# A change to a kernel

A Trainium2 kernel in raw Bass. Each change is traced through the code before it is run; then its result is given, and at the end why.

## The reference

~~~python
import numpy as np
import jax
import jax.numpy as jnp
def _softmax(x, axis=-1):
    return jax.nn.softmax(x, axis=axis)
def _gelu(x):
    return jax.nn.gelu(x, approximate=True)
def _silu(x):
    return jax.nn.silu(x)
def _sigmoid(x):
    return jax.nn.sigmoid(x)
def _layernorm(x, axis=-1, eps=1e-05):
    m = jnp.mean(x, axis=axis, keepdims=True)
    v = jnp.var(x, axis=axis, keepdims=True)
    return (x - m) / jnp.sqrt(v + eps)
def _scatter_add(tgt, idx, src, axis=0):
    return tgt.at[idx].add(src)
def _segment_sum(src, seg, n):
    return jax.ops.segment_sum(src, seg, n)
kernel_name = 'mk_adj_resnorm_d2_adj_r2_86e014'
def setup_inputs(seed: int=0):
    np.random.seed(seed)
    _w = jnp.asarray
    def _rec_inputs():
        import jax
        import jax.numpy as jnp
        _gk = jax.random.key(seed)
        x = -0.0002928 + 1 * jax.random.normal(jax.random.fold_in(_gk, 1), (16, 512, 256), jnp.float32)
        _a = jax.random.bernoulli(jax.random.fold_in(_gk, 2), 0.00390625, (16, 512, 512))
        _a = jnp.logical_or(_a, jnp.swapaxes(_a, -1, -2))
        _a = jnp.logical_or(_a, jnp.eye(512, dtype=bool))
        adj = _a.astype(jnp.int32)
        return (x, adj)
    x, adj = _rec_inputs()
    def _L0_gnn_setup():
        import jax, jax.numpy as jnp
        import numpy as np
        L = 3
        D = 256
        B, N = (8, 512)
        EPS = 1e-05
        def layernorm(x, gamma, beta):
            mu = jnp.mean(x, axis=-1, keepdims=True)
            var = jnp.var(x, axis=-1, keepdims=True)
            return (x - mu) * jax.lax.rsqrt(var + EPS) * gamma + beta
        key = jax.random.key(seed)
        ks = jax.random.split(key, 12)
        s = 1.0 / np.sqrt(D)
        node_features = jax.random.normal(ks[0], (B, N, D), dtype=jnp.float32)
        adjacency_matrix = jax.random.randint(ks[1], (B, N, N), 0, 2, dtype=jnp.int32)
        return {'node_features': node_features, 'adjacency_matrix': adjacency_matrix, 'attn_w': jax.random.normal(ks[2], (L, 2 * D), dtype=jnp.float32) * (1.0 / np.sqrt(2 * D)), 'attn_b': jax.random.normal(ks[3], (L,), dtype=jnp.float32) * 0.01, 'W1': jax.random.normal(ks[4], (L, D, 4 * D), dtype=jnp.float32) * s, 'b1': jnp.zeros((L, 4 * D), dtype=jnp.float32), 'W2': jax.random.normal(ks[5], (L, 4 * D, D), dtype=jnp.float32) * (1.0 / np.sqrt(4 * D)), 'b2': jnp.zeros((L, D), dtype=jnp.float32), 'g1': jnp.ones((L, D), dtype=jnp.float32), 'beta1': jnp.zeros((L, D), dtype=jnp.float32), 'g2': jnp.ones((L, D), dtype=jnp.float32), 'beta2': jnp.zeros((L, D), dtype=jnp.float32)}
    _L0_gnn_all = _L0_gnn_setup()
    _L0_gnn_in = {k: v for k, v in _L0_gnn_all.items() if k in ('attn_w', 'attn_b', 'W1', 'b1', 'W2', 'b2', 'g1', 'beta1', 'g2', 'beta2')}
    del _L0_gnn_all
    def _L1_gnn_setup():
        import jax, jax.numpy as jnp
        import numpy as np
        ALPHA = 0.2
        K_NUM = 16
        NEG_INF = -9000000000000000.0
        key = jax.random.key(seed)
        k1, k2, k3, k4 = jax.random.split(key, 4)
        B, N, F_in, F_out = (4, 1024, 256, 256)
        h = jax.random.normal(k1, (B, N, F_in), dtype=jnp.float32)
        adj = jax.random.randint(k2, (B, N, N), 0, 2, dtype=jnp.int32)
        def xavier(k, shape, gain=1.414):
            fan_in, fan_out = (shape[0], shape[1])
            bound = gain * np.sqrt(6.0 / (fan_in + fan_out))
            return jax.random.uniform(k, shape, jnp.float32, -bound, bound)
        W = xavier(k3, (F_in, F_out))
        a = xavier(k4, (2 * F_out, 1))
        return {'h': h, 'adj': adj, 'W': W, 'a': a}
    _L1_gnn_all = _L1_gnn_setup()
    _L1_gnn_in = {k: v for k, v in _L1_gnn_all.items() if k in ('W', 'a')}
    del _L1_gnn_all
    return {'x': x, 'adj': adj, 'L0_gnn_attn_w': _L0_gnn_in['attn_w'], 'L0_gnn_attn_b': _L0_gnn_in['attn_b'], 'L0_gnn_W1': _L0_gnn_in['W1'], 'L0_gnn_b1': _L0_gnn_in['b1'], 'L0_gnn_W2': _L0_gnn_in['W2'], 'L0_gnn_b2': _L0_gnn_in['b2'], 'L0_gnn_g1': _L0_gnn_in['g1'], 'L0_gnn_beta1': _L0_gnn_in['beta1'], 'L0_gnn_g2': _L0_gnn_in['g2'], 'L0_gnn_beta2': _L0_gnn_in['beta2'], 'L1_gnn_W': _L1_gnn_in['W'], 'L1_gnn_a': _L1_gnn_in['a']}
def reference(x, adj, L0_gnn_attn_w, L0_gnn_attn_b, L0_gnn_W1, L0_gnn_b1, L0_gnn_W2, L0_gnn_b2, L0_gnn_g1, L0_gnn_beta1, L0_gnn_g2, L0_gnn_beta2, L1_gnn_W, L1_gnn_a):
    import jax
    import jax.numpy as jnp
    def _L0_gnn_ref(node_features, adjacency_matrix, attn_w, attn_b, W1, b1, W2, b2, g1, beta1, g2, beta2):
        import jax, jax.numpy as jnp
        import numpy as np
        L = 3
        D = 256
        B, N = (8, 512)
        EPS = 1e-05
        def layernorm(x, gamma, beta):
            mu = jnp.mean(x, axis=-1, keepdims=True)
            var = jnp.var(x, axis=-1, keepdims=True)
            return (x - mu) * jax.lax.rsqrt(var + EPS) * gamma + beta
        n = adjacency_matrix.shape[-1]
        mask = adjacency_matrix.astype(jnp.float32) + jnp.eye(n, dtype=jnp.float32) > 0
        x = node_features
        d = x.shape[-1]
        for l in range(attn_w.shape[0]):
            si = x @ attn_w[l, :d]
            sj = x @ attn_w[l, d:]
            scores = si[:, :, None] + sj[:, None, :] + attn_b[l]
            scores = jnp.where(scores >= 0, scores, 0.2 * scores)
            scores = jnp.where(mask, scores, -jnp.inf)
            attn = jax.nn.softmax(scores, axis=-1)
            agg = jnp.einsum('bij,bjd->bid', attn, x)
            h = layernorm(x + agg, g1[l], beta1[l])
            ff = jax.nn.gelu(h @ W1[l] + b1[l], approximate=False) @ W2[l] + b2[l]
            x = layernorm(h + ff, g2[l], beta2[l])
        return x
    def _L1_gnn_ref(h, adj, W, a):
        import jax, jax.numpy as jnp
        import numpy as np
        ALPHA = 0.2
        K_NUM = 16
        NEG_INF = -9000000000000000.0
        F_out = W.shape[1]
        Wh = jnp.einsum('bnf,fo->bno', h, W)
        a1, a2 = (a[:F_out, 0], a[F_out:, 0])
        e_src = Wh @ a1
        e_dst = Wh @ a2
        e = e_src[:, :, None] + e_dst[:, None, :]
        e = jnp.where(e > 0, e, ALPHA * e)
        e = jnp.where(adj > 0, e, NEG_INF)
        attention = jax.nn.softmax(e, axis=2)
        topk_vals = jax.lax.top_k(attention, K_NUM)[0]
        kth = topk_vals[:, :, -1:]
        attention = jnp.where(attention < kth, 0.0, attention)
        h_prime = jnp.einsum('bij,bjo->bio', attention, Wh)
        return jax.nn.elu(h_prime)
    x = _layernorm(x + _L0_gnn_ref(x, adj, L0_gnn_attn_w, L0_gnn_attn_b, L0_gnn_W1, L0_gnn_b1, L0_gnn_W2, L0_gnn_b2, L0_gnn_g1, L0_gnn_beta1, L0_gnn_g2, L0_gnn_beta2), axis=-1)
    x = _layernorm(x + _L1_gnn_ref(x, adj, L1_gnn_W, L1_gnn_a), axis=-1)
    return x
_drawn_inputs = setup_inputs
def setup_inputs(seed=0):
    import zlib
    import numpy as np
    out = dict(_drawn_inputs(seed))
    spreads = {'L0_gnn_b1': (0.0, 0.1),
     'L0_gnn_b2': (0.0, 0.1),
     'L0_gnn_g1': (1.0, 0.2),
     'L0_gnn_beta1': (0.0, 0.1),
     'L0_gnn_g2': (1.0, 0.2),
     'L0_gnn_beta2': (0.0, 0.1)}
    factors = {'L0_gnn_attn_b': 64.0}
    for name, (base, spread) in spreads.items():
        noise = np.random.default_rng([zlib.crc32(name.encode()), seed]).standard_normal(out[name].shape)
        drawn = base * np.exp(spread * noise) if base else spread * noise
        out[name] = jnp.asarray(drawn.astype(out[name].dtype))
    for name, factor in factors.items():
        out[name] = (out[name] * factor).astype(out[name].dtype)
    return out
~~~

## The kernel

This version passes the check below. Parts that the changes do not touch are left out, as marked.

~~~python
import concourse.bass as bass
from concourse import mybir
from contextlib import ExitStack
B, N, D, F = 16, 512, 256, 1024
FFN_LAYERS = 3
LAST = FFN_LAYERS
LAYERS = FFN_LAYERS + 1
P = 128
NT = N // P
DT = D // P
FT = F // P
EPS = 1e-5
SLOPE = 0.2
MASKED = 9e15
TOP = 16
STREAMS = LAYERS
ORDER = (2, 1, 0, 3)
ROUNDS = B + LAYERS - 1
SLOTS = ROUNDS * LAYERS
HIDDEN = 3
BODY = STREAMS * LAYERS
FIRST_STEP = -3
LOOP_FIRST = (LAYERS - 1) * LAYERS + 2
LOOP_COUNT = (SLOTS - LAYERS * (LAYERS - 1) - 2 - LOOP_FIRST) // BODY
def slot(j):
    if not 0 <= j < SLOTS:
        return None
    layer = ORDER[j % LAYERS]
    b = j // LAYERS - layer
    return (layer, b) if 0 <= b < B else None
def is_ffn(j):
    return slot(j) is not None and slot(j)[0] < FFN_LAYERS
def is_last(j):
    return slot(j) is not None and slot(j)[0] == LAST
def is_skip(j):
    return slot(j) is not None and slot(j)[0] == FFN_LAYERS - 1
def is_first(j):
    return slot(j) is not None and slot(j)[0] == 0
def is_any(j):
    return slot(j) is not None
def before(kind, j):
    return sum(1 for m in range(max(0, min(j, SLOTS))) if kind(m))
def hidden(k, f):
    return (FT * before(is_ffn, k) + f) % HIDDEN
def scores_at(k):
    return 4 if is_last(k + 1) else 6
class Step:
    def __init__(self, k, turn=None):
        self.k, self.turn = k, turn
    def count(self, kind, j, per, extra=0):
        c = per * before(kind, j) + extra
        if self.turn is None:
            return c
        return self.turn * (per * (before(kind, LOOP_FIRST + BODY) - before(kind, LOOP_FIRST))) + c
    def batch(self, j):
        b = slot(j)[1]
        return b if self.turn is None else self.turn * STREAMS + b
def run_steps(engine, step):
    for k in range(FIRST_STEP, LOOP_FIRST):
        step(Step(k))
    with engine.Fori(0, LOOP_COUNT) as turn:
        for k in range(LOOP_FIRST, LOOP_FIRST + BODY):
            step(Step(k, turn))
    for k in range(LOOP_FIRST + LOOP_COUNT * BODY, SLOTS + 1):
        step(Step(k))
def gnn_kernel(nc, x, adj, attn_w, attn_b, W1, b1, W2, b2, g1, beta1, g2, beta2, W, a, out):
    f32, f32r, bf16, i32 = (mybir.dt.float32, mybir.dt.float32r, mybir.dt.bfloat16, mybir.dt.int32)
    ALU = mybir.AluOpType
    ACT = mybir.ActivationFunctionType
# ... lines 70 to 73 left out
    with ctx:
        def sb(name, shape, dt=f32):
            return ctx.enter_context(nc.sbuf_tensor(name, shape, dt))
        def bank(name):
            return ctx.enter_context(nc.psum_tensor(name, [P, 512], f32))
        def sem(name):
            return ctx.enter_context(nc.semaphore(name))
# ... lines 81 to 88 left out
        g1_b = sb("g1_b", [P, FFN_LAYERS, D])
        beta1_b = sb("beta1_b", [P, FFN_LAYERS, D])
        g2_b = sb("g2_b", [P, FFN_LAYERS, D])
        beta2_b = sb("beta2_b", [P, FFN_LAYERS, D])
# ... lines 93 to 97 left out
        feat = [sb(f"feat{q}", [P, NT, D]) for q in range(STREAMS)]
        mask = [sb(f"mask{q}", [P, NT, N], bf16) for q in range(STREAMS)]
        wh = sb("wh", [P, NT, D])
        prob = [sb(f"prob{i}", [P, NT, N]) for i in range(2)]
        small = sb("small", [P, N])
        hid = [sb(f"hid{i}", [P, NT, D]) for i in range(2)]
# ... lines 104 to 115 left out
        stats = {n: sb(f"stats_{n}", [P, NT, 6]) for n in ("att", "fin", "ffn", "skip")}
        mom = {n: sb(f"mom_{n}", [P, NT, 2]) for n in ("att", "fin", "ffn", "skip")}
        veps = {n: sb(f"veps_{n}", [P, NT]) for n in ("att", "fin", "ffn", "skip")}
        rstd = {n: sb(f"rstd_{n}", [P, NT]) for n in ("att", "fin", "ffn", "skip")}
        tb = [bank(f"tb{i}") for i in range(2)]
# ... lines 121 to 142 left out
        xT_out = sem("xT_out")
# ... lines 144 to 151 left out
        xT_copied = sem("xT_copied")
        wh_copied = sem("wh_copied")
        elu_exp = sem("elu_exp")
# ... lines 155 to 159 left out
        elu_in = sem("elu_in")
        ab_read = sem("ab_read")
        last_ab_read = sem("last_ab_read")
        att_var = sem("att_var")
# ... lines 164 to 169 left out
        ffn_norm = sem("ffn_norm")
# ... lines 171 to 179 left out
        skip_rstd = sem("skip_rstd")
        def stream(j):
            return slot(j)[1] % STREAMS
        chunks = []
# ... lines 184 to 192 left out
        def staged(c):
            return hid[c % 2][:, :, :].rearrange("p t d -> p (t d)")
# ... lines 195 to 201 left out
        N_CONSTS = 10
        block = ctx.enter_context(nc.Block())
        @block.sync
        def _(sp):
            for n, (dst, src) in enumerate(load_views()):
                if n:
                    src = src.partition_broadcast(P)
                sp.dma_start(dst, src).then_inc(consts_loaded, 16)
            with nc.allow_non_contiguous_dma(reason="one small load of a bias, turned"):
                sp.dma_start(b1_col[:, :], b1.rearrange("l (f p) -> p (l f)", p=P)).then_inc(consts_loaded, 16)
            for c, (src, hi, lo) in enumerate(chunks):
                if c >= 2:
                    sp.wait_ge(weights_lo, c - 1)
                dst = staged(c)
                if len(src.shape) == 3:
                    dst = dst.rearrange("p (f n) -> p f n", n=D)
                sp.dma_start(dst, src).then_inc(weights_in[c % 2], 16)
            def step(s):
                k = s.k
                j = k + 3
                if is_first(j):
                    if is_last(k):
                        sp.wait_ge(fin_sum, s.count(is_last, k + 1, 1))
                    elif before(is_first, j):
                        sp.wait_ge(dots_done, s.count(is_any, j - 3, 1))
                    sp.dma_start(feat[stream(j)][:, :, :], x_v[s.batch(j)]).then_inc(x_loaded, 16)
                if is_last(k - 1):
                    sp.wait_ge(fin_norm, s.count(is_last, k, 1))
                    sp.dma_start(out_v[s.batch(k - 1)], wh[:, :, :]).then_inc(stored, 16)
            run_steps(sp, step)
            sp.wait_ge(stored, 16 * B)
        @block.gpsimd
        def _(pool):
# ... lines 235 to 241 left out
            pool.wait_ge(consts_loaded, 16 * N_CONSTS)
            def power(kind):
                return g.tensor_tensor(rstd[kind][:, :], veps[kind][:, :], minus_half[:, :], ALU.pow)
            def may_wait():
                g.tensor_tensor(waited[:, :], minus_half[:, :], minus_half[:, :], ALU.mult)
                pool.drain()
            def load_adjacency(s, j):
                if is_first(j):
                    if before(is_any, j - 2):
                        pool.wait_ge(masked_done, s.count(is_any, j - 2, NT))
                        may_wait()
                    g.dma_start(mask[stream(j)][:, :, :], adj_v[s.batch(j)]).then_inc(adj_loaded, 16)
                if is_last(j):
                    pool.wait_ge(masked_done, s.count(is_any, j - 6, NT))
                    may_wait()
                    for t in range(NT):
# ... lines 258 to 277 left out
            def score_sum(s, j, t):
                pool.wait_ge(relu_done, s.count(is_any, j, NT, t + 1))
                p = prob[j % 2][:, t, :]
                g.tensor_tensor(p, p, small[:, :], ALU.add).then_inc(score_made, 1)
            def step(s):
                k = s.k
                if is_ffn(k):
                    l = slot(k)[0]
                    pool.wait_ge(hT_out, s.count(is_ffn, k + 1, DT))
                    h = hid[k % 2][:, :, :]
                    bias = b2_b[:, l:l + 1, :].to_broadcast([P, NT, D])
                    g.tensor_tensor(h, h, bias, ALU.add).then_inc(plus_b2, 1)
                if is_skip(k - 2):
                    pool.wait_ge(skip_var, s.count(is_skip, k - 1, 1))
                    power("skip").then_inc(skip_rstd, 1)
                if is_ffn(k - 1):
                    pool.wait_ge(ffn_var, s.count(is_ffn, k, 1))
                    power("ffn").then_inc(ffn_rstd, 1)
                load_adjacency(s, k + 4)
                if is_skip(k - 1):
                    pool.wait_ge(ffn_norm, s.count(is_ffn, k, 1))
                    may_wait()
                    g.dma_start(feat[stream(k - 1)][:, :, :], x_v[s.batch(k - 1)], accum_op=ALU.add)\
                     .then_inc(skip_added, 16)
                for t in range(NT):
                    masks(s, k + 2, t)
                if is_ffn(k + 1):
                    pool.wait_ge(att_var, s.count(is_ffn, k + 2, 1))
                    power("att").then_inc(att_rstd, 1)
                if is_last(k - 1):
                    pool.wait_ge(fin_var, s.count(is_last, k, 1))
                    power("fin").then_inc(fin_rstd, 1)
                if is_any(k + 2):
                    for t in range(NT):
                        score_sum(s, k + 2, t)
            run_steps(pool, step)
        @block.scalar
        def _(act):
            ac = nc.scalar
            for c, (src, hi, lo) in enumerate(chunks):
                act.wait_ge(weights_in[c % 2], 16 * (c // 2 + 1))
                ac.activation(hi, staged(c), ACT.Copy).then_inc(weights_hi, 1)
            act.wait_ge(consts_loaded, 16 * N_CONSTS)
            def exponentials(s, j, t):
                act.wait_ge(masked_done, s.count(is_any, j, NT, t + 1))
                p = prob[j % 2][:, t, :]
                ac.activation(p, p, ACT.Exp, bias=low[:, j % 2, t:t + 1], scale=-1.0,
                              accum_out=den[:, j % 2, t:t + 1]).then_inc(exp_done, 1)
            def copy_pT(s, j, t):
                if is_last(j):
                    turned, copied, kind, bank = last_pT_out, last_pT_copied, is_last, tb[1]
                else:
                    turned, copied, kind, bank = pT_out, pT_copied, is_ffn, tb[t % 2]
                act.wait_ge(turned, s.count(kind, j, NT, t + 1))
                ac.activation(prob[j % 2][:, t, :], bank[:, :], ACT.Copy).then_inc(copied, 1)
            def source_scores(s, j, t):
                if t == 0:
                    act.wait_ge(sj_out, s.count(is_any, j + 1, 1))
                    if before(is_any, j):
                        act.wait_ge(score_made, s.count(is_any, j, NT))
                    ac.activation(small[:, :], sj[:, :], ACT.Copy, scale=SLOPE).then_inc(small_done, 1)
                    act.wait_ge(small_done, s.count(is_any, j + 1, 1))
                    if is_last(j - 2):
                        act.wait_ge(last_agg_out, s.count(is_last, j - 1, NT))
                ac.activation(prob[j % 2][:, t, :], small[:, :], ACT.Relu, bias=source[:, j % 2, t:t + 1],
                              scale=(1.0 - SLOPE) / SLOPE).then_inc(relu_done, 1)
            def step(s):
                k = s.k
                for f in range(FT):
                    if is_ffn(k):
                        l = slot(k)[0]
                        act.wait_ge(up_out, s.count(is_ffn, k, FT, f + 1))
                        if f >= HIDDEN or before(is_ffn, k):
                            act.wait_ge(down_out, s.count(is_ffn, k, FT, f + 1 - HIDDEN))
                        if f >= 2 or before(is_ffn, k):
                            act.wait_ge(gl_done, s.count(is_ffn, k, FT, f - 1))
                        b, i = b1_col[:, l * FT + f:l * FT + f + 1], hidden(k, f)
                        ac.activation(gh[:, i, :], fb[f % 2][:, :], ACT.Gelu, bias=b)
                        ac.activation(gf[:, f % 2, :], fb[f % 2][:, :], ACT.Gelu, bias=b).then_inc(gelu_done, 1)
                    if is_any(k + 1) and f == 1 and not is_last(k):
                        for t in range(NT):
                            exponentials(s, k + 1, t)
                    if is_last(k - 1) and f == 1:
                        act.wait_ge(elu_in, s.count(is_last, k, 1))
                        ac.activation(wh[:, :, :], wh[:, :, :], ACT.Exp).then_inc(elu_exp, 1)
                    j = k + 2
                    if f == 1 and is_last(j):
                        if before(is_last, j):
                            act.wait_ge(stored, s.count(is_last, j, 16))
                        for h in range(2):
                            act.wait_ge(wh_out, s.count(is_last, j, 2, h + 1))
                            rows = wh[:, 2 * h:2 * h + 2, :].rearrange("p t d -> p (t d)")
                            ac.activation(rows, ab[h][:, :], ACT.Copy).then_inc(wh_copied, 1)
                    if is_ffn(k + 1):
                        if f == 1:
                            copy_pT(s, k + 1, 0)
                            copy_pT(s, k + 1, 1)
                        if f in ((1,) if is_last(k) else (2, 3)):
                            copy_pT(s, k + 1, 2 if is_last(k) else f)
                            if is_last(k):
                                copy_pT(s, k + 1, 3)
                        if f == 6:
                            for d in range(DT):
                                act.wait_ge(hT_out, s.count(is_ffn, k + 1, DT, d + 1))
                                ac.activation(hTh[:, d, :], tb[d][:, :], ACT.Copy).then_inc(hTh_done, 1)
                    if is_last(k) and 2 <= f <= 5:
                        copy_pT(s, k, f - 2)
                    if is_last(k + 1):
                        if is_any(k + 2) and f in (4, 5):
                            source_scores(s, k + 2, 2 * f - 8)
                            source_scores(s, k + 2, 2 * f - 7)
                    else:
                        if is_any(k + 2) and f == 7 and not is_last(k):
                            source_scores(s, k + 2, 0)
                            source_scores(s, k + 2, 1)
                    if f == 0 and is_any(k + 1) and not is_last(k):
                        if is_last(k - 1):
                            source_scores(s, k + 1, 0)
                            source_scores(s, k + 1, 1)
                        source_scores(s, k + 1, 2)
                        source_scores(s, k + 1, 3)
                if is_last(k + 1):
                    if is_any(k + 2):
                        for t in range(NT):
                            exponentials(s, k + 2, t)
                j = k + 3
                if is_last(j):
                    for d in range(DT):
                        act.wait_ge(xT_out, s.count(is_last, j, DT, d + 1))
                        ac.activation(prob[j % 2][:, d, :], tb[d][:, :], ACT.Copy).then_inc(xT_copied, 1)
            run_steps(act, step)
        @block.vector
        def _(dve):
            v = nc.vector
            for c, (src, hi, lo) in enumerate(chunks):
                dve.wait_ge(weights_hi, c + 1)
                v.tensor_tensor(lo, staged(c), hi.bitcast(f32), ALU.subtract).then_inc(weights_lo, 1)
            dve.wait_ge(consts_loaded, 16 * N_CONSTS)
            def moments(kind, rows, done):
                dve.drain()
                for t in range(NT):
                    v.bn_aggr(mom[kind][:, t, :], stats[kind][:, t, :])
                dve.drain()
                v.tensor_scalar(veps[kind][:, :], mom[kind][:, :, 1], EPS, None, ALU.add).then_inc(done, 1)
            def variance(kind, rows, done):
                dve.drain()
                for t in range(NT):
                    v.bn_stats(stats[kind][:, t, :], rows[:, t, :])
                moments(kind, rows, done)
            def centre(kind, rows, gamma):
                for t in range(NT):
                    v.scalar_tensor_tensor(out=rows[:, t, :], in0=rows[:, t, :], scalar=mom[kind][:, t, 0:1],
                                           in1=gamma, op0=ALU.subtract, op1=ALU.mult)
                dve.drain()
            def scale(kind, rows, dst, beta, done):
                for t in range(NT):
                    last = v.scalar_tensor_tensor(out=dst[:, t, :], in0=rows[:, t, :], scalar=rstd[kind][:, t:t + 1],
                                                  in1=beta, op0=ALU.mult, op1=ALU.add)
                last.then_inc(done, 1)
            def normalise(kind, rows, dst, done):
                for t in range(NT):
                    last = v.tensor_scalar(dst[:, t, :], rows[:, t, :], mom[kind][:, t, 0:1],
                                           rstd[kind][:, t:t + 1], ALU.subtract, ALU.mult)
                last.then_inc(done, 1)
            def cut(s, j, t):
                p, rest = prob[j % 2][:, t, :], ab[1][:, :]
                dve.wait_ge(exp_done, s.count(is_any, j, NT, t + 1))
                v.tensor_copy(carrier[:, 0, t:t + 1], minus_half[:, t:t + 1])
                v.max(top[:, t % 2, 0:8], p)
                dve.drain()
                v.match_replace(rest, top[:, t % 2, 0:8], p, -1.0)
                dve.drain()
                v.max(top[:, t % 2, 8:16], rest)
                dve.drain()
                v.scalar_tensor_tensor(out=p, in0=p, scalar=top[:, t % 2, TOP - 1:TOP], in1=p,
                                       op0=ALU.is_ge, op1=ALU.mult).then_inc(cut_done, 1)
            def masked_scores(s, j, t):
                dve.wait_ge(score_made, s.count(is_any, j, NT, t + 1))
                if t == 0:
                    dve.wait_ge(mask_made, s.count(is_first, j + 1, NT))
                    if before(is_last, j + 1):
                        dve.wait_ge(diag_made, s.count(is_last, j + 1, NT))
                v.tensor_copy(carrier[:, 1, t:t + 1], minus_half[:, t:t + 1])
                p = prob[j % 2][:, t, :]
                v.tensor_tensor_reduce(out=p, in0=p, in1=mask[stream(j)][:, t, :], scale=-1.0, scalar=3e38, op0=ALU.add,
                                       op1=ALU.min, accum_out=low[:, j % 2, t:t + 1]).then_inc(masked_done, 1)
            def dots(s, j, n):
                l = slot(j)[0]
                if l == LAST:
                    rows, vec = wh, a_b[:, n, :]
                    dve.wait_ge(wh_copied, s.count(is_last, j + 1, 2))
                else:
                    rows, vec = feat[stream(j)], attn_b_w[:, l, n, :]
                    if l == 0:
                        dve.wait_ge(x_loaded, s.count(is_first, j + 1, 16))
                for t in range(NT):
                    if is_last(j - 2):
                        products = hid[j % 2][:, t, :]
                    else:
                        products = prob[j % 2][:, 2 * n + t // 2, t % 2 * D:(t % 2 + 1) * D]
                    v.tensor_tensor_reduce(out=products, in0=rows[:, t, :], in1=vec, scale=1.0, scalar=0.0, op0=ALU.mult,
                                           op1=ALU.add, accum_out=dot[:, j % 2, n, t:t + 1])
                if n == 1 or is_last(j - 2):
                    dve.drain()
                if n == 1:
                    bias = 0.0 if l == LAST else attn_bias[:, l:l + 1]
                    v.tensor_scalar(source[:, j % 2, :], dot[:, j % 2, 0, :], bias, 1.0 - SLOPE,
                                    ALU.add, ALU.mult).then_inc(dots_done, 1)
            def attended(s, j, h):
                q, rows = stream(j), hid[j % 2]
                if h == 0:
                    dve.drain()
                    dve.wait_ge(exp_done, s.count(is_any, j + 1, NT))
                    v.reciprocal(rden[:, :], den[:, j % 2, :])
                    dve.drain()
                if is_last(j):
                    dve.wait_ge(last_agg_out, s.count(is_last, j, NT, 2 * h + 2))
                else:
                    dve.wait_ge(agg_out, s.count(is_ffn, j, NT, 2 * h + 2))
                for t in (2 * h, 2 * h + 1):
                    got = ab[h][:, (t % 2) * D:(t % 2 + 1) * D]
                    if is_last(j):
                        last = v.tensor_scalar(rows[:, t, :], got, rden[:, t:t + 1], None, ALU.mult)
                    else:
                        last = v.scalar_tensor_tensor(out=rows[:, t, :], in0=got, scalar=rden[:, t:t + 1],
                                                      in1=feat[q][:, t, :], op0=ALU.mult, op1=ALU.add)
                last.then_inc(last_ab_read if is_last(j) else ab_read, 1)
                if not is_last(j):
                    dve.drain()
                    for t in (2 * h, 2 * h + 1):
                        v.bn_stats(stats["att"][:, t, :], rows[:, t, :])
            def step(s):
                k = s.k
                for f in range(FT):
# ... lines 512 to 521 left out
                    if f == 0:
                        if is_ffn(k - 1):
                            h = hid[(k - 1) % 2]
                            dve.wait_ge(down_out, s.count(is_ffn, k, FT))
                            dve.wait_ge(plus_b2, s.count(is_ffn, k, 1))
                            for i in range(2):
                                rows = h[:, 2 * i:2 * i + 2, :].rearrange("p t d -> p (t d)")
                                v.tensor_tensor(rows, yb[i][:, :], rows, ALU.add).then_inc(ffn_sum, 1)
                    if f == 1:
                        if is_ffn(k - 1):
                            variance("ffn", hid[(k - 1) % 2], ffn_var)
                    if f == 2 and is_ffn(k - 1):
                        l, h = slot(k - 1)[0], hid[(k - 1) % 2]
                        centre("ffn", h, g2_b[:, l, :])
                        dve.wait_ge(ffn_rstd, s.count(is_ffn, k, 1))
                        scale("ffn", h, feat[stream(k - 1)], beta2_b[:, l, :], ffn_norm)
                        dve.drain()
                    if is_ffn(k + 1):
                        l, h = slot(k + 1)[0], hid[(k + 1) % 2]
                        if f == 3:
                            attended(s, k + 1, 0)
                        if f == 4:
                            attended(s, k + 1, 1)
                            moments("att", h, att_var)
                            centre("att", h, g1_b[:, l, :])
                        if f == 5:
                            dve.wait_ge(att_rstd, s.count(is_ffn, k + 2, 1))
                            scale("att", h, h, beta1_b[:, l, :], att_norm)
                        if f == 6:
                            for d in range(DT):
                                dve.wait_ge(hTh_done, s.count(is_ffn, k + 1, DT, d + 1))
                                v.tensor_tensor(hTl[:, d, :], tb[d][:, :], hTh[:, d, :].bitcast(f32), ALU.subtract)\
                                 .then_inc(hTl_done, 1)
                    if is_any(k + 2) and f in ((2, 3) if is_last(k + 1) else (3, 5)):
                        dots(s, k + 2, f // 3 if is_last(k + 1) else (f - 3) // 2)
                    if is_last(k + 1):
                        if 3 <= f < 6:
                            cut(s, k + 1, f - 3)
                        if f in (6, 7) and is_any(k + 2):
                            masked_scores(s, k + 2, 2 * (f - 6))
                            masked_scores(s, k + 2, 2 * (f - 6) + 1)
                        if f == 7:
                            cut(s, k + 1, 3)
                    if f == 6 and is_skip(k - 1):
                        q = stream(k - 1)
                        dve.wait_ge(skip_added, s.count(is_skip, k, 16))
                        v.tensor_copy(carrier[:, 2, :], minus_half[:, :])
                        variance("skip", feat[q], skip_var)
                    if f == 6 and is_last(k):
                        attended(s, k, 0)
                        attended(s, k, 1)
                        dve.drain()
                        v.tensor_scalar(wh[:, :, :], hid[k % 2][:, :, :], 0.0, None, ALU.min).then_inc(elu_in, 1)
                    if is_last(k - 1):
                        if f == 2:
                            dve.wait_ge(elu_exp, s.count(is_last, k, 1))
                            v.scalar_tensor_tensor(out=wh[:, :, :], in0=wh[:, :, :], scalar=-1.0,
                                                   in1=feat[stream(k - 1)][:, :, :], op0=ALU.add, op1=ALU.add)
                            dve.drain()
                            v.scalar_tensor_tensor(out=wh[:, :, :], in0=hid[(k - 1) % 2][:, :, :], scalar=0.0,
                                                   in1=wh[:, :, :], op0=ALU.max, op1=ALU.add).then_inc(fin_sum, 1)
                        if f == 4:
                            variance("fin", wh, fin_var)
                        if f == 7:
                            dve.wait_ge(fin_rstd, s.count(is_last, k, 1))
                            normalise("fin", wh, wh, fin_norm)
                    if f == 7 and is_skip(k - 3):
                        q = stream(k - 3)
                        dve.wait_ge(skip_rstd, s.count(is_skip, k - 2, 1))
                        normalise("skip", feat[q], feat[q], skip_norm)
            run_steps(dve, step)
        @block.tensor
        def _(pe):
# ... lines 595 to 597 left out
            pe.wait_ge(weights_lo, len(chunks))
            def transpose4(dst, tiles):
                for n, tile in enumerate(tiles):
                    last = te.transpose(dst[:, n * P:(n + 1) * P], tile, ident[:, :])
                return last
            def targets(s, j):
                pe.wait_ge(dots_done, s.count(is_any, j + 1, 1))
                if is_ffn(j - 1):
                    pe.wait_ge(hTh_done, s.count(is_ffn, j - 1, DT, 1))
                    pe.wait_ge(hTl_done, s.count(is_ffn, j - 1, DT, 1))
                transpose4(sj, [dot[:, j % 2, 1, t:t + 1].to_broadcast([P, P]) for t in range(NT)])\
                    .then_inc(sj_out, 1)
            def turn(s, j, t):
                if is_last(j):
                    pe.wait_ge(cut_done, s.count(is_last, j, NT, t + 1))
                    if t:
                        pe.wait_ge(last_pT_copied, s.count(is_last, j, NT, t))
                else:
                    pe.wait_ge(exp_done, s.count(is_any, j, NT, t + 1))
                    if t >= 2:
                        pe.wait_ge(pT_copied, s.count(is_ffn, j, NT, t - 1))
                b = 1 if is_last(j) else t % 2
                transpose4(tb[b], [prob[j % 2][:, t, i * P:(i + 1) * P] for i in range(NT)])\
                    .then_inc(last_pT_out if is_last(j) else pT_out, 1)
            def aggregate(s, j, t):
                if is_last(j):
                    x_rows, done = wh, last_agg_out
                    if t % 2 == 0 and is_ffn(j + 1):
                        pe.wait_ge(ab_read, s.count(is_ffn, j + 1, 2, t // 2 + 1))
                    pe.wait_ge(last_pT_copied, s.count(is_last, j, NT, t + 1))
                else:
                    x_rows, done = feat[stream(j)], agg_out
                    if t % 2 == 0:
                        if before(is_ffn, j):
                            pe.wait_ge(ab_read, s.count(is_ffn, j, 2))
                        if is_last(j - 2):
                            pe.wait_ge(last_ab_read, s.count(is_last, j, 2))
                        if is_last(j - 1):
                            pe.wait_ge(cut_done, s.count(is_last, j, NT))
                        if is_last(j + 1):
                            pe.wait_ge(wh_copied, s.count(is_last, j + 2, 2))
                    pe.wait_ge(pT_copied, s.count(is_ffn, j, NT, t + 1))
                for i in range(NT):
                    last = te.matmul(ab[t // 2][:, (t % 2) * D:(t % 2 + 1) * D],
                                     prob[j % 2][:, t, i * P:(i + 1) * P], x_rows[:, i, :],
                                     start=(i == 0), stop=(i == NT - 1))
                last.then_inc(done, 1)
            def up(s, k, f):
                l = slot(k)[0]
                if f >= 2 or before(is_ffn, k):
                    pe.wait_ge(gelu_done, s.count(is_ffn, k, FT, f - 1))
                cols = slice(f * P, (f + 1) * P)
                for n, (w, h) in enumerate([(w1h, hTh), (w1l, hTh), (w1h, hTl)]):
                    for d in range(DT):
                        if f == 0 and n != 1:
                            pe.wait_ge((hTh_done, None, hTl_done)[n], s.count(is_ffn, k, DT, d + 1))
                        last = te.matmul(fb[f % 2][:, :], w[:, l, d, cols], h[:, d, :],
                                         start=(n == 0 and d == 0), stop=(n == 2 and d == DT - 1))
                last.then_inc(up_out, 1)
            def down(s, k, f):
                l = slot(k)[0]
                pe.wait_ge(gl_done, s.count(is_ffn, k, FT, f + 1))
                for t in range(NT):
                    if f == 0 and t % 2 == 0 and before(is_ffn, k):
                        pe.wait_ge(ffn_sum, s.count(is_ffn, k, 2, t // 2 - 1))
                    rows = yb[t // 2][:, (t % 2) * D:(t % 2 + 1) * D]
                    for n, (g, w) in enumerate([(gh, w2h), (gh, w2l), (gl, w2h)]):
                        i = hidden(k, f) if g is gh else f % 2
                        last = te.matmul(rows, g[:, i, t * P:(t + 1) * P], w[:, l, f, :],
                                         start=(f == 0 and n == 0 and t % 2 == 0),
                                         stop=(f == FT - 1 and n == 2), skip_group_check=True)
                last.then_inc(down_out, 1)
            def turn_features(s, j):
                q = stream(j)
                pe.wait_ge(skip_norm, s.count(is_skip, j - 3, 1))
                pe.wait_ge(small_done, s.count(is_any, j, 1))
                for d in range(DT):
                    transpose4(tb[d], [feat[q][:, t, d * P:(d + 1) * P] for t in range(NT)]).then_inc(xT_out, 1)
            def features(s, j):
                pe.wait_ge(ab_read, s.count(is_ffn, j - 1, 2))
                for d in range(DT):
                    pe.wait_ge(xT_copied, s.count(is_last, j, DT, d + 1))
                for t in range(NT):
                    for d in range(DT):
                        last = te.matmul(ab[t // 2][:, (t % 2) * D:(t % 2 + 1) * D],
                                         prob[j % 2][:, d, t * P:(t + 1) * P], wg[:, d, :],
                                         start=(d == 0), stop=(d == DT - 1))
                    if t % 2:
                        last.then_inc(wh_out, 1)
            def step(s):
                k = s.k
                for f in range(FT):
                    if is_ffn(k + 1) and f in (2, 3) and not is_last(k):
                        turn(s, k + 1, f)
                    if is_ffn(k):
                        if f + 2 < FT:
                            up(s, k, f + 2)
                        down(s, k, f)
                    if f == 0 and is_last(k + 2):
                        features(s, k + 2)
                    if is_ffn(k + 1):
                        if f == 1:
                            turn(s, k + 1, 0)
                            turn(s, k + 1, 1)
                        if is_last(k):
                            if f == 1:
                                turn(s, k + 1, 2)
                                aggregate(s, k + 1, 0)
                                turn(s, k + 1, 3)
                                for t in range(1, NT):
                                    aggregate(s, k + 1, t)
                        else:
                            if 1 <= f <= 3:
                                aggregate(s, k + 1, f - 1)
                            if f == 3:
                                aggregate(s, k + 1, 3)
                    if is_last(k):
                        if 2 <= f <= 5:
                            turn(s, k, f - 2)
                        if 4 <= f <= 5:
                            aggregate(s, k, f - 4)
                    if is_ffn(k + 1):
                        if f == 5:
                            if is_last(k):
                                pe.wait_ge(last_pT_copied, s.count(is_last, k + 1, NT))
                            pe.wait_ge(att_norm, s.count(is_ffn, k + 2, 1))
                            h = hid[(k + 1) % 2]
                            for d in range(DT):
                                transpose4(tb[d], [h[:, t, d * P:(d + 1) * P] for t in range(NT)]).then_inc(hT_out, 1)
                    if f == 5 and is_last(k):
                        aggregate(s, k, 2)
                        aggregate(s, k, 3)
                    if is_ffn(k + 1):
                        if f == 6:
                            up(s, k + 1, 0)
                        if f == 7:
                            up(s, k + 1, 1)
                    if f == scores_at(k) and is_any(k + 2):
                        targets(s, k + 2)
                if is_last(k + 3):
                    turn_features(s, k + 3)
            run_steps(pe, step)
_INS = ["x", "adj", "L0_gnn_attn_w", "L0_gnn_attn_b", "L0_gnn_W1", "L0_gnn_b1", "L0_gnn_W2", "L0_gnn_b2",
        "L0_gnn_g1", "L0_gnn_beta1", "L0_gnn_g2", "L0_gnn_beta2", "L1_gnn_W", "L1_gnn_a"]
_OUT = (B, N, D)
def kernel(**inputs):
    import numpy as np
    import concourse.bacc as bacc
    from concourse import mybir as mb
    from concourse.bass_utils import run_bass_kernel_spmd
    nc = bacc.Bacc("TRN2", target_bir_lowering=False, num_devices=1)
    arrays, args = {}, []
    for name in _INS:
        v = np.ascontiguousarray(inputs[name])
        arrays[f"in_{name}"] = v
        args.append(nc.dram_tensor(f"in_{name}", v.shape, mb.dt.from_np(v.dtype), kind="ExternalInput").ap())
    args.append(nc.dram_tensor("out_0", _OUT, mb.dt.float32, kind="ExternalOutput").ap())
# ... lines 755 to 758 left out
~~~

## The check

Each version is built for the chip and then run in the instruction-level simulator with its race detector on. The run must end, and the outputs must be finite and agree with the reference within bounds. A version can fail by a data race, a semaphore race, a deadlock, NaN or inf, wrong values, a read of memory that it has not written, or a refusal by the build. The simulator fills memory that was never written with NaN and refuses most reads of bytes that still belong to an earlier tile.

## Change 1, to the kernel above

~~~diff
--- before.py
+++ after.py
@@ -42,6 +42,8 @@
     return sum(1 for m in range(max(0, min(j, SLOTS))) if kind(m))
 def hidden(k, f):
     return (FT * before(is_ffn, k) + f) % HIDDEN
+def dots_at(k):
+    return (2, 3) if is_last(k + 1) else (5, 6) if is_last(k) else (3, 5)
 def scores_at(k):
     return 4 if is_last(k + 1) else 6
 class Step:
@@ -354,13 +356,20 @@
                         b, i = b1_col[:, l * FT + f:l * FT + f + 1], hidden(k, f)
                         ac.activation(gh[:, i, :], fb[f % 2][:, :], ACT.Gelu, bias=b)
                         ac.activation(gf[:, f % 2, :], fb[f % 2][:, :], ACT.Gelu, bias=b).then_inc(gelu_done, 1)
+                    if f == 0 and is_any(k + 1) and not is_last(k):
+                        if is_last(k - 1):
+                            source_scores(s, k + 1, 0)
+                            source_scores(s, k + 1, 1)
+                        source_scores(s, k + 1, 2)
+                        source_scores(s, k + 1, 3)
                     if is_any(k + 1) and f == 1 and not is_last(k):
                         for t in range(NT):
                             exponentials(s, k + 1, t)
-                    if is_last(k - 1) and f == 1:
-                        act.wait_ge(elu_in, s.count(is_last, k, 1))
-                        ac.activation(wh[:, :, :], wh[:, :, :], ACT.Exp).then_inc(elu_exp, 1)
                     j = k + 2
+                    if f == 0 and is_last(j):
+                        for d in range(DT):
+                            act.wait_ge(xT_out, s.count(is_last, j, DT, d + 1))
+                            ac.activation(prob[j % 2][:, d, :], tb[d][:, :], ACT.Copy).then_inc(xT_copied, 1)
                     if f == 1 and is_last(j):
                         if before(is_last, j):
                             act.wait_ge(stored, s.count(is_last, j, 16))
@@ -372,39 +381,29 @@
                         if f == 1:
                             copy_pT(s, k + 1, 0)
                             copy_pT(s, k + 1, 1)
-                        if f in ((1,) if is_last(k) else (2, 3)):
-                            copy_pT(s, k + 1, 2 if is_last(k) else f)
-                            if is_last(k):
-                                copy_pT(s, k + 1, 3)
+                        if f == (1 if is_last(k) else 2):
+                            copy_pT(s, k + 1, 2)
+                            copy_pT(s, k + 1, 3)
                         if f == 6:
                             for d in range(DT):
                                 act.wait_ge(hT_out, s.count(is_ffn, k + 1, DT, d + 1))
                                 ac.activation(hTh[:, d, :], tb[d][:, :], ACT.Copy).then_inc(hTh_done, 1)
+                    if is_last(k - 1) and f == 1:
+                        act.wait_ge(elu_in, s.count(is_last, k, 1))
+                        ac.activation(wh[:, :, :], wh[:, :, :], ACT.Exp).then_inc(elu_exp, 1)
                     if is_last(k) and 2 <= f <= 5:
                         copy_pT(s, k, f - 2)
                     if is_last(k + 1):
-                        if is_any(k + 2) and f in (4, 5):
-                            source_scores(s, k + 2, 2 * f - 8)
-                            source_scores(s, k + 2, 2 * f - 7)
-                    else:
-                        if is_any(k + 2) and f == 7 and not is_last(k):
-                            source_scores(s, k + 2, 0)
-                            source_scores(s, k + 2, 1)
-                    if f == 0 and is_any(k + 1) and not is_last(k):
-                        if is_last(k - 1):
-                            source_scores(s, k + 1, 0)
-                            source_scores(s, k + 1, 1)
-                        source_scores(s, k + 1, 2)
-                        source_scores(s, k + 1, 3)
+                        if is_any(k + 2) and f in (5, 6):
+                            source_scores(s, k + 2, 2 * f - 10)
+                            source_scores(s, k + 2, 2 * f - 9)
+                    elif is_any(k + 2) and f == 7 and not is_last(k):
+                        source_scores(s, k + 2, 0)
+                        source_scores(s, k + 2, 1)
                 if is_last(k + 1):
                     if is_any(k + 2):
                         for t in range(NT):
                             exponentials(s, k + 2, t)
-                j = k + 3
-                if is_last(j):
-                    for d in range(DT):
-                        act.wait_ge(xT_out, s.count(is_last, j, DT, d + 1))
-                        ac.activation(prob[j % 2][:, d, :], tb[d][:, :], ACT.Copy).then_inc(xT_copied, 1)
             run_steps(act, step)
         @block.vector
         def _(dve):
@@ -424,9 +423,9 @@
                 for t in range(NT):
                     v.bn_stats(stats[kind][:, t, :], rows[:, t, :])
                 moments(kind, rows, done)
-            def centre(kind, rows, gamma):
-                for t in range(NT):
-                    v.scalar_tensor_tensor(out=rows[:, t, :], in0=rows[:, t, :], scalar=mom[kind][:, t, 0:1],
+            def centre(kind, rows, dst, gamma):
+                for t in range(NT):
+                    v.scalar_tensor_tensor(out=dst[:, t, :], in0=rows[:, t, :], scalar=mom[kind][:, t, 0:1],
                                            in1=gamma, op0=ALU.subtract, op1=ALU.mult)
                 dve.drain()
             def scale(kind, rows, dst, beta, done):
@@ -531,19 +530,27 @@
                         if is_ffn(k - 1):
                             variance("ffn", hid[(k - 1) % 2], ffn_var)
                     if f == 2 and is_ffn(k - 1):
-                        l, h = slot(k - 1)[0], hid[(k - 1) % 2]
-                        centre("ffn", h, g2_b[:, l, :])
+                        centre("ffn", hid[(k - 1) % 2], feat[stream(k - 1)], g2_b[:, slot(k - 1)[0], :])
+                    if f == 2 and is_last(k) and is_ffn(k + 1):
+                        attended(s, k + 1, 0)
+                    if f == 3 and is_last(k) and is_ffn(k + 1):
+                        h = hid[(k + 1) % 2]
+                        attended(s, k + 1, 1)
+                        moments("att", h, att_var)
+                        centre("att", h, h, g1_b[:, slot(k + 1)[0], :])
+                    if f == (4 if is_last(k) else 2) and is_ffn(k - 1):
                         dve.wait_ge(ffn_rstd, s.count(is_ffn, k, 1))
-                        scale("ffn", h, feat[stream(k - 1)], beta2_b[:, l, :], ffn_norm)
+                        rows = feat[stream(k - 1)]
+                        scale("ffn", rows, rows, beta2_b[:, slot(k - 1)[0], :], ffn_norm)
                         dve.drain()
                     if is_ffn(k + 1):
                         l, h = slot(k + 1)[0], hid[(k + 1) % 2]
-                        if f == 3:
+                        if f == 3 and not is_last(k):
                             attended(s, k + 1, 0)
-                        if f == 4:
+                        if f == 4 and not is_last(k):
                             attended(s, k + 1, 1)
                             moments("att", h, att_var)
-                            centre("att", h, g1_b[:, l, :])
+                            centre("att", h, h, g1_b[:, l, :])
                         if f == 5:
                             dve.wait_ge(att_rstd, s.count(is_ffn, k + 2, 1))
                             scale("att", h, h, beta1_b[:, l, :], att_norm)
@@ -552,15 +559,15 @@
                                 dve.wait_ge(hTh_done, s.count(is_ffn, k + 1, DT, d + 1))
                                 v.tensor_tensor(hTl[:, d, :], tb[d][:, :], hTh[:, d, :].bitcast(f32), ALU.subtract)\
                                  .then_inc(hTl_done, 1)
-                    if is_any(k + 2) and f in ((2, 3) if is_last(k + 1) else (3, 5)):
-                        dots(s, k + 2, f // 3 if is_last(k + 1) else (f - 3) // 2)
+                    if is_any(k + 2) and f in dots_at(k):
+                        dots(s, k + 2, dots_at(k).index(f))
                     if is_last(k + 1):
-                        if 3 <= f < 6:
-                            cut(s, k + 1, f - 3)
-                        if f in (6, 7) and is_any(k + 2):
-                            masked_scores(s, k + 2, 2 * (f - 6))
-                            masked_scores(s, k + 2, 2 * (f - 6) + 1)
+                        if 4 <= f < 7:
+                            cut(s, k + 1, f - 4)
                         if f == 7:
+                            if is_any(k + 2):
+                                for t in range(NT):
+                                    masked_scores(s, k + 2, t)
                             cut(s, k + 1, 3)
                     if f == 6 and is_skip(k - 1):
                         q = stream(k - 1)
@@ -580,7 +587,7 @@
                             dve.drain()
                             v.scalar_tensor_tensor(out=wh[:, :, :], in0=hid[(k - 1) % 2][:, :, :], scalar=0.0,
                                                    in1=wh[:, :, :], op0=ALU.max, op1=ALU.add).then_inc(fin_sum, 1)
-                        if f == 4:
+                        if f == 6:
                             variance("fin", wh, fin_var)
                         if f == 7:
                             dve.wait_ge(fin_rstd, s.count(is_last, k, 1))
@@ -687,13 +694,19 @@
             def step(s):
                 k = s.k
                 for f in range(FT):
-                    if is_ffn(k + 1) and f in (2, 3) and not is_last(k):
-                        turn(s, k + 1, f)
+                    if is_ffn(k + 1) and not is_last(k):
+                        if f == 2:
+                            turn(s, k + 1, 2)
+                        if f == 3:
+                            aggregate(s, k + 1, 2)
+                            aggregate(s, k + 1, 3)
                     if is_ffn(k):
                         if f + 2 < FT:
                             up(s, k, f + 2)
                         down(s, k, f)
                     if f == 0 and is_last(k + 2):
+                        turn_features(s, k + 2)
+                    if f == 1 and is_last(k + 2):
                         features(s, k + 2)
                     if is_ffn(k + 1):
                         if f == 1:
@@ -707,10 +720,10 @@
                                 for t in range(1, NT):
                                     aggregate(s, k + 1, t)
                         else:
-                            if 1 <= f <= 3:
+                            if f == 2:
+                                turn(s, k + 1, 3)
+                            if f in (1, 2):
                                 aggregate(s, k + 1, f - 1)
-                            if f == 3:
-                                aggregate(s, k + 1, 3)
                     if is_last(k):
                         if 2 <= f <= 5:
                             turn(s, k, f - 2)
@@ -734,8 +747,6 @@
                             up(s, k + 1, 1)
                     if f == scores_at(k) and is_any(k + 2):
                         targets(s, k + 2)
-                if is_last(k + 3):
-                    turn_features(s, k + 3)
             run_steps(pe, step)
 _INS = ["x", "adj", "L0_gnn_attn_w", "L0_gnn_attn_b", "L0_gnn_W1", "L0_gnn_b1", "L0_gnn_W2", "L0_gnn_b2",
         "L0_gnn_g1", "L0_gnn_beta1", "L0_gnn_g2", "L0_gnn_beta2", "L1_gnn_W", "L1_gnn_a"]
~~~

### Trace

1. Hunks in order.
 - `dots_at(k)`: when slot k is last, dots move from f=3,5 to f=5,6.
 - ACT: the f=0 `source_scores` go earlier. The `xT` copy moves from the end of step j-3 to f=0 of step j-2 (tb, prob). The wh Exp moves after the `pT` copies. `copy_pT` 2 and 3 both run at f=2. For last(k+1), the relu pairs move to f=5,6.
 - DVE: `centre` gains a `dst`, and for ffn it writes feat instead of hid. For last(k), `attended(k+1)` runs at f=2,3 and the ffn `scale` at f=4. Cuts move to f=4..7, all masked scores to f=7, fin variance to f=6.
 - PE: turn 3 and aggregates 2,3 are reordered. `turn_features` moves to f=0 of step j-2, `features` to f=1.

2. Slot classes: k%4 = 0,1,2,3 is layer 2 (skip), 1, 0 (first), last. The first last slot is 15. The loop runs steps 14..61, 16 per trip for 3 trips. Every new predicate uses offsets within those already used, so per-trip counts stay linear. For j=19, `skip_norm` is `before(is_skip, 16)` = 2 (slots 8, 12), plus 4 per turn. That matches batch 1, whose skip slot is 12.

3. Does `turn_features` overwrite live data in tb? At step k=j-2 the latest earlier tb readers are ACT's hTh and DVE's hTl copies for slot k and, as sj is tb[0], ACT's `small` copy for slot k+1, for which `turn_features` waits `small_done`. `up(s, k, 0)`, one step earlier, waits both `hTh_done` and `hTl_done` for d=0,1. In the tail (j=71, 75) slot k is not ffn, and the preceding hT and pT users finished behind earlier waits in PE's stream. The next writer is `turn(k+1, 0)` at f=1. `features` precedes it there and executes `pe.wait_ge(xT_copied, ...)` for both d. No overlap remains on tb.

4. Does the `xT` copy damage prob? j and j-2 are both odd, so it fills prob[1], last read by `aggregate(k)` in step k-1. The copy waits `xT_out`, which follows those matmuls; PE matmuls complete in program order. DVE's products for slot j go to the same prob[1], but `dots` first waits `wh_copied`, which follows `wh_out` and so the matmuls reading xT. Slot k+1's relu and exp use prob[0].

5. Does `features` overwrite ab early? It waits `ab_read` for all ffn slots through k. The last slot's reads have no direct wait. For j=75, slot 71 reads ab in DVE step 71 f=6. `turn_features` waits `skip_norm` for slot 68, which DVE posts at step 71 f=7, later in the same stream. For j=71 it is steps 67 f=6 and 67 f=7. The ordering is transitive.

6. Is there a cycle at k%4=1, f=0? ACT runs gelu(0), relu 2,3 for k+1, then waits `xT_out`. PE runs up(2), needing gelu(0), down(0), needing the first gl, then `turn_features`. That waits `small_done` through slot j-1, posted at ACT step k-1 f=7. The relus come before ACT's wait, so Pool's `score_sum` and DVE's masked scores progress. At f=1 ACT issues gelu(1) before the exponentials and the wh wait, so PE's up(3) and down(1) can reach `features`. The gl and part of the masked code is left out, so their exact place in DVE's f loop is not established here.

7. Is there a cycle at f=2 with both `pT` copies? PE: turn(2) needs pT_copied 1; up(4) needs gelu(0..2); down(2) needs gl(2); turn(3) needs pT_copied 2. ACT does gelu(2), then copy 2 and copy 3. Copy 3 needs down(2), hence gl(2), whose gelu was already issued. At f=3 aggregates 2,3 need pT_copied 3 and 4, both from ACT f=2, before gelu(3). gelu(3) needs up(3) from PE f=1 and down(0). No loop forms.

8. hid parity in last steps: slots k-1 and k+1 share hid[0]. `centre` reads hid and writes feat[stream(k-1)] at f=2, with a drain, before `attended(k+1, 0)` writes hid. The later ffn scale reads `rows = feat[stream(k-1)]`, so nothing needs the replaced hid. ffn and att have separate mom, veps, rstd and stats.

9. Who sees feat half-normalised between f=2 and f=4? For k=4m+3, slot k-1 is batch m. attended(k+1) reads batch m-1. The dots for slot k+2=4(m+1)+1 are batch m, exactly those rows. They run at f=5,6, after the scale and `dve.drain()` at f=4. PE's own reads of feat for k-1 ended before `agg_out`, which DVE awaited. The incoming x DMA at this step targets batch m+1, same stream as m-3.

10. Dots at f=5,6 write hid[k%2]. attended(k) also writes it at f=6, but later in the DVE code, and `if n == 1 or is_last(j - 2)` drains. PE `targets` at f=6 waits `dots_done`; DVE's f=6 block before dots needs only hTh, made at ACT f=6 from hT at PE f=5. att_norm at f=5 comes after the f=4 `ffn_rstd` wait, and Pool computes ffn before att. PE's `aggregate(k, 0)` at f=4 waits `ab_read` from f=2. Consistent.

11. For k%4=2: targets f=4, relus at ACT f=5,6, Pool sums, masked scores at DVE f=7, then cut 3, then exponentials at the end of ACT's step. Pool waits on nothing DVE does later in that step. ab[1] as cut scratch is protected by `pe.wait_ge(cut_done, ...)` in the next aggregate, and DVE has passed `wh_copied` earlier.

12. sj reuse with the later small copy: targets in step k+1 waits the hTh of slot k+2, which ACT makes at f=6 after copying sj. In step 66, where slot 66 is idle, dots for 68 would follow DVE's masked scores of 67, which need the small copy; those masked lines are partly left out.

13. The wh Exp now follows the `pT` copies, which need PE turns 0,1 only. PE there does not need DVE f=2. fin variance at f=6 and the `fin_rstd` wait at f=7 sit on either side of Pool's fin power, which comes after att_var (DVE f=4) and before `score_sum`. The wh store and later overwrite keep the `stored` wait.

14. Weighing. Operands keep the shapes and memories of legal forms, and in-place feat scaling is element-aligned. The riskiest new access is the split ffn normalisation through feat, closed by `dots_at` giving (5, 6) after the f=4 drain. Next is tb in `turn_features`, closed by the `xT_copied` wait in `features`. No fault follows from the printed lines; the forecast is a pass, with residual risk in the left-out DVE lines and in long transitive orderings.

Verdict before the run: it passes the check (chance of passing: 80 in 100).

### Result

The version passed the check.

## Why change 1 passed

A near version gave wrong values:

~~~text
output 0 (16, 512, 256): relative error 7.564e-01 (under 2e-2 is asked for); farthest at (8, 321, 195): -3.750087022781372 for 2.3354856967926025
~~~

From that version to this one:

~~~diff
--- before.py
+++ after.py
@@ -424,7 +424,7 @@
                     v.bn_stats(stats[kind][:, t, :], rows[:, t, :])
                 moments(kind, rows, done)
-            def centre(kind, rows, gamma):
-                for t in range(NT):
-                    v.scalar_tensor_tensor(out=rows[:, t, :], in0=rows[:, t, :], scalar=mom[kind][:, t, 0:1],
+            def centre(kind, rows, dst, gamma):
+                for t in range(NT):
+                    v.scalar_tensor_tensor(out=dst[:, t, :], in0=rows[:, t, :], scalar=mom[kind][:, t, 0:1],
                                            in1=gamma, op0=ALU.subtract, op1=ALU.mult)
                 dve.drain()
@@ -530,16 +530,17 @@
                         if is_ffn(k - 1):
                             variance("ffn", hid[(k - 1) % 2], ffn_var)
+                    if f == 2 and is_ffn(k - 1):
+                        centre("ffn", hid[(k - 1) % 2], feat[stream(k - 1)], g2_b[:, slot(k - 1)[0], :])
                     if f == 2 and is_last(k) and is_ffn(k + 1):
                         attended(s, k + 1, 0)
-                    if f == 2 and is_ffn(k - 1):
-                        centre("ffn", hid[(k - 1) % 2], g2_b[:, slot(k - 1)[0], :])
                     if f == 3 and is_last(k) and is_ffn(k + 1):
                         h = hid[(k + 1) % 2]
                         attended(s, k + 1, 1)
                         moments("att", h, att_var)
-                        centre("att", h, g1_b[:, slot(k + 1)[0], :])
+                        centre("att", h, h, g1_b[:, slot(k + 1)[0], :])
                     if f == (4 if is_last(k) else 2) and is_ffn(k - 1):
                         dve.wait_ge(ffn_rstd, s.count(is_ffn, k, 1))
-                        scale("ffn", hid[(k - 1) % 2], feat[stream(k - 1)], beta2_b[:, slot(k - 1)[0], :], ffn_norm)
+                        rows = feat[stream(k - 1)]
+                        scale("ffn", rows, rows, beta2_b[:, slot(k - 1)[0], :], ffn_norm)
                         dve.drain()
                     if is_ffn(k + 1):
@@ -550,5 +551,5 @@
                             attended(s, k + 1, 1)
                             moments("att", h, att_var)
-                            centre("att", h, g1_b[:, l, :])
+                            centre("att", h, h, g1_b[:, l, :])
                         if f == 5:
                             dve.wait_ge(att_rstd, s.count(is_ffn, k + 2, 1))
~~~

The easiest place to break is a step with `is_last(k)` true. Up to k=63, slots k-1 and k+1 are then both ffn and, k being odd, share hid[0]. The change moves `attended(s, k + 1, 0)` up to f=2 and delays the ffn `scale` to f=4, so hid would have to hold two slots at once. `centre("ffn", hid[(k - 1) % 2], feat[stream(k - 1)], ...)` prevents that. It stands before `attended`, ends in `dve.drain()`, and leaves the centred rows in feat, where `scale("ffn", rows, rows, ...)` finds them.

The near version ran `attended(s, k + 1, 0)` first and then centred hid in place. Row tiles 0 and 1 of slot k-1 were replaced. The same tiles of slot k+1 were shifted by the ffn mean and multiplied by g2 after their statistics were taken. At f=3 `attended(s, k + 1, 1)` replaced tiles 2 and 3 before the f=4 `scale` read hid. All of this is in program order on one engine, with a `dve.drain()` after each of these writes before the rows are touched again, and no race is reported, only a relative error of 7.564e-01. With k=4m+3, slot k-1 is batch m for m from 3 to 15, which includes the reported batch 8.

In the earlier passing kernel, centre and scale both ran at f=2, before `attended` at f=3. The rule comes from the code: a buffer's last read must precede its reuse.

The trace in hindsight. The forecast was right. Step 8 decided it: it saw that slots k-1 and k+1 share hid[0], that `centre` reads hid before `attended(k+1, 0)` writes it, and that the later scale reads feat. Step 9 added that nobody reads the half-normalised feat rows in between. Steps 6 and 12 rested partly on left-out DVE lines (the place of gl and of the masked scores). The pass settles those doubts for the simulator; a run on a chip is not run.

To carry over. When work on one of two alternating buffers is moved ahead of the previous user's last stage, list every later read of the old contents by buffer parity, and check that the live value was moved to other storage before the first overwrite, since a same-engine overwrite that a drain or a wait orders raises no race.
